# A change to a kernel

A Trainium2 kernel in raw Bass for eight cores. Each change is traced through the code before it is run; then its result is given, and at the end why.

## The inputs

From the reference program:

~~~python
kernel_name = 'mk_sandwich_d1_jaxref_1024_b598ff'
def setup_inputs(seed: int = 0):
    np.random.seed(seed)
    _w = jnp.asarray
    def _L0_attn_setup():
        import jax, jax.numpy as jnp
        import numpy as np
        B, N, E, H = (8, 2048, 1024, 16)
        D = E // H
        key = jax.random.key(seed)
        kx, kw1, kb1, kw2, kb2 = jax.random.split(key, 5)
        scale = 0.02
        return {'x': jax.random.normal(kx, (B, N, E), dtype=jnp.float32), 'Wqkv': jax.random.normal(kw1, (3 * E, E), dtype=jnp.float32) * scale, 'bqkv': jax.random.normal(kb1, (3 * E,), dtype=jnp.float32) * scale, 'Wo': jax.random.normal(kw2, (E, E), dtype=jnp.float32) * scale, 'bo': jax.random.normal(kb2, (E,), dtype=jnp.float32) * scale}
    _L0_attn_in = _L0_attn_setup()
    def _L0_ffn_setup():
        import jax, jax.numpy as jnp
        import numpy as np
        EPS = 1e-05
        def rmsnorm(x):
            return x * jax.lax.rsqrt(jnp.mean(x * x, axis=-1, keepdims=True) + EPS)
        def act_quant(x):
            scale = 127.0 / jnp.clip(jnp.max(jnp.abs(x), axis=-1, keepdims=True), 1e-05)
            q = jnp.clip(jnp.round(x * scale), -128.0, 127.0) / scale
            return x + jax.lax.stop_gradient(q - x)
        def weight_quant(w):
            scale = 1.0 / jnp.clip(jnp.mean(jnp.abs(w)), 1e-05)
            q = jnp.clip(jnp.round(w * scale), -1.0, 1.0) / scale
            return w + jax.lax.stop_gradient(q - w)
        def bitlinear(x, w, b):
            xq = act_quant(rmsnorm(x))
            wq = weight_quant(w)
            return jnp.einsum('bsd,fd->bsf', xq, wq) + b
        key = jax.random.key(seed)
        k0, k1, k2 = jax.random.split(key, 3)
        B, S, D, F = (2, 8192, 1024, 4096)
        x = jax.random.normal(k0, (B, S, D), dtype=jnp.float32)
        w1 = jax.random.normal(k1, (F, D), dtype=jnp.float32) * (1.0 / np.sqrt(D))
        b1 = jnp.zeros((F,), dtype=jnp.float32)
        w2 = jax.random.normal(k2, (D, F), dtype=jnp.float32) * (1.0 / np.sqrt(F))
        b2 = jnp.zeros((D,), dtype=jnp.float32)
        return {'x': x, 'w1': w1, 'b1': b1, 'w2': w2, 'b2': b2}
    _L0_ffn_in = _L0_ffn_setup()
    _d = {
        "L0_attn_x": _L0_attn_in["x"],
        "L0_attn_Wqkv": _L0_attn_in["Wqkv"],
        "L0_attn_bqkv": _L0_attn_in["bqkv"],
        "L0_attn_Wo": _L0_attn_in["Wo"],
        "L0_attn_bo": _L0_attn_in["bo"],
        "L0_ffn_w1": _L0_ffn_in["w1"],
        "L0_ffn_b1": _L0_ffn_in["b1"],
        "L0_ffn_w2": _L0_ffn_in["w2"],
        "L0_ffn_b2": _L0_ffn_in["b2"],
    }
    _x0 = _d["L0_attn_x"]
    _d["L0_attn_x"] = jax.random.normal(jax.random.fold_in(jax.random.key(seed), 1), (8, 8192, 1024), dtype=_x0.dtype)
    del _x0
    return _d
~~~

## The kernel

This version passes the check below. Parts that the changes do not touch are left out, as marked.

~~~python
import numpy as np
import ml_dtypes
from contextlib import ExitStack
import concourse.bass as bass
import concourse.mybir as mybir
from concourse.bass_utils import run_bass_kernel_spmd
F32 = mybir.dt.float32
F16 = mybir.dt.float16
BF16 = mybir.dt.bfloat16
FP8 = mybir.dt.float8e4
AX = mybir.AxisListType.X
ALU = mybir.AluOpType
ACT = mybir.ActivationFunctionType
E, H, D, FF = 1024, 16, 64, 4096
EPS = 1e-5
MAGIC = 1536.0
NST = 16
MEAN_SLOT = 25
LAG_V, LAG_S, LAG_O = 2, 4, 5
class Own:
    def __init__(self, eng, sem):
        self.eng, self.sem, self.n = eng, sem, 0
    def done(self, ins):
        self.n += 1
        ins.then_inc(self.sem, 1)
    def wait(self):
        self.eng.wait_ge(self.sem, self.n)
def build_program(nst=NST, mean_slot=MEAN_SLOT):
    s_len = 512 * nst
    nt = 4 * nst
# ... lines 31 to 33 left out
    def ext(name, shape, dt=F32):
        return nc.dram_tensor(name, shape, dt, kind="ExternalInput").ap()
# ... lines 36 to 42 left out
    db1 = ext("b1", [1, FF])
    dw2 = ext("w2T", [FF, E])
    db2 = ext("b2", [1, E])
    dqm = ext("qmask", [8, 128], BF16)
    dkm = ext("kmask", [8, 128], BF16)
    did = ext("ident", [128, 128], BF16)
    dout = nc.dram_tensor("out", [s_len, E], F32, kind="ExternalOutput").ap()
    vscr = nc.dram_tensor("vscr", [nt, 2, 64, E], BF16, kind="Internal").ap()
    oscr = nc.dram_tensor("oscr", [nst, 128, 8, 16, 32], BF16, kind="Internal").ap()
    w1scr = nc.dram_tensor("w1scr", [128, 4 * FF], BF16, kind="Internal").ap()
    w2scr = nc.dram_tensor("w2scr", [128, 16 * E], BF16, kind="Internal").ap()
    with ExitStack() as ctx:
        def tile(stack, name, shape, dt=F32):
            return stack.enter_context(nc.sbuf_tensor(name, shape, dt))
        nhalf = tile(ctx, "nhalf", [128, 4])
        idb = tile(ctx, "idb", [128, 128], BF16)
        mmag = tile(ctx, "mmag", [128, 1])
        pmag = tile(ctx, "pmag", [128, 1])
        m192 = tile(ctx, "m192", [128, 1])
        p192 = tile(ctx, "p192", [128, 1])
        wtot = tile(ctx, "wtot", [128, 2])
        wmean = tile(ctx, "wmean", [128, 2])
        wsc = tile(ctx, "wsc", [128, 2])
        wm127 = tile(ctx, "wm127", [128, 2])
        bny = tile(ctx, "bny", [128, 12])
        bnz = tile(ctx, "bnz", [128, 12])
        bnf = tile(ctx, "bnf", [128, 12])
        gm = tile(ctx, "gm", [128, 4])
        mvy = [tile(ctx, "mvy%d" % i, [128, 2]) for i in range(2)]
        mvz = [tile(ctx, "mvz%d" % i, [128, 2]) for i in range(2)]
        mvf = [tile(ctx, "mvf%d" % i, [128, 2]) for i in range(2)]
        cy = [tile(ctx, "cy%d" % i, [128, 1]) for i in range(6)]
        k2 = [tile(ctx, "k2_%d" % i, [128, 1]) for i in range(6)]
        two = tile(ctx, "two", [128, 18])
        ry, rz, ra, rf, rg, ssg, k1, ssh, gca = ([two[:, 2 * n + i:2 * n + i + 1] for i in range(2)] for n in range(9))
        pts = tile(ctx, "pts", [128, 8])
        pt = [pts[:, i:i + 1] for i in range(8)]
        sv = tile(ctx, "sv", [128, 10])
        cf, amx, mcl, rcl, cca, ccb, gmx, gcl, grc = (sv[:, i:i + 1] for i in range(9))
        with ExitStack() as actx:
            xs = [tile(actx, "xs%d" % i, [128, E]) for i in range(4)]
            wst = [tile(actx, "wst%d" % i, [128, 1024]) for i in range(3)]
            wr = tile(actx, "wr", [128, 1024], BF16)
            w8 = [tile(actx, "w8_%d" % i, [128, 1024], FP8) for i in range(2)]
            wq = tile(actx, "wq", [128, 8, 3 * E], BF16)
            tT = [tile(actx, "tT%d" % i, [128, 8, 512], BF16) for i in range(2)]
            tn = [tile(actx, "tn%d" % i, [128, E], BF16) for i in range(2)]
            qT, kT = [None, None], [None, None]
            for i in range(2):
                qT[i] = tile(actx, "qT%d" % i, [72, 64 * 128], BF16)
                kT[i] = tile(actx, "kT%d" % i, [72, 64 * 128], BF16)
            oT = [tile(actx, "oT%d" % i, [128, 8, 16, 32], BF16) for i in range(2)]
            vh = [tile(actx, "vh%d" % i, [128, 16, D], BF16) for i in range(4)]
            vn = [tile(actx, "vn%d" % i, [128, E], BF16) for i in range(2)]
            pT = tile(actx, "pT", [128, 16, 128], BF16)
            bvb = tile(actx, "bvb", [128, E])
            sc = tile(actx, "sc", [128, 16, 32])
            pn = tile(actx, "pn", [128, 16, 32], BF16)
            bqk = tile(actx, "bqk_sb", [128, 16])
            wacc = tile(actx, "wacc", [128, 64])
            bnx = tile(actx, "bnx", [128, 4, 12])
            mvx = tile(actx, "mvx", [128, 4, 2])
            vex = tile(actx, "vex", [128, 4])
# ... lines 106 to 110 left out
        with ExitStack() as bctx:
            wo = tile(bctx, "wo", [128, 8, E], BF16)
            ol = [tile(bctx, "ol%d" % i, [128, 8, 128], BF16) for i in range(3)]
            xb, zb = [None] * 2, [None] * 5
            xb[0] = tile(bctx, "xb0", [128, E])
            bob = tile(bctx, "bob", [128, E])
            uq = tile(bctx, "uq", [128, E], F16)
            w1 = tile(bctx, "w1", [128, 8, FF], FP8)
            yb = tile(bctx, "yb", [128, E])
            zb[0] = tile(bctx, "zb0", [128, E])
            zb[1] = tile(bctx, "zb1", [128, E])
            uT = [tile(bctx, "uT%d" % i, [128, 128, 8], BF16) for i in range(2)]
            ust = tile(bctx, "ust", [128, E], BF16)
            for i in range(2, 5):
                zb[i] = tile(bctx, "zb%d" % i, [128, E])
            xb[1] = tile(bctx, "xb1", [128, E])
            b2b = tile(bctx, "b2b", [128, E])
            b1b = tile(bctx, "b1b", [128, FF])
            hb = tile(bctx, "hb", [128, FF])
            w2 = tile(bctx, "w2", [128, 32, E], FP8)
            gT = [tile(bctx, "gT%d" % i, [128, 128, 32], BF16) for i in range(2)]
            gq = tile(bctx, "gq", [128, FF], F16)
            gsq = tile(bctx, "gsq", [128, FF], BF16)
            fb = [tile(bctx, "fb%d" % i, [128, E]) for i in range(2)]
        with ExitStack() as pa:
            pj = pa.enter_context(nc.psum_tensor("pj", [128, 3, 512], F32))
            pX = pa.enter_context(nc.psum_tensor("pX", [128, 8, 128], BF16))
            pS = pa.enter_context(nc.psum_tensor("pS", [128, 2, 512], F32))
            pO = pa.enter_context(nc.psum_tensor("pO", [128, 2, 512], F32))
        with ExitStack() as pb:
            pY = pb.enter_context(nc.psum_tensor("pY", [128, E], F32))
            pH = pb.enter_context(nc.psum_tensor("pH", [128, 2, 1024], F32))
            pF = pb.enter_context(nc.psum_tensor("pF", [128, E], F32))
        names = ["wqL%d" % i for i in range(6)]
        names += ["xF%d" % i for i in range(4)] + ["xL%d" % i for i in range(4)] + ["wL%d" % i for i in range(3)]
        names += ["idL", "vW0", "vW1", "w8S0", "w8S1", "cL", "woL", "mskL", "ptZ"]
        names += ["vR%d" % i for i in range(4)]
        names += ["mvR", "rsR", "tNm", "tX", "tE", "uqT", "uC", "uLs", "uLp", "pjR", "qkE", "vE", "sR", "dS", "eP", "nD", "tD", "avR",
                  "oE", "oF", "aA", "totR", "meanR", "mS", "wrR", "w8R", "onesR"]
        names += ["gcR", "gqT", "gQ"] + ["gL%d" % i for i in range(4)] + ["w1L", "w2L", "boL", "b1L", "b2L"] + ["oL%d" % i for i in range(3)]
        names += ["xbL0", "xbL1", "oSt0", "oSt1", "oStZ", "fRh"]
        names += ["yR", "hR", "fR", "yE", "hE", "fE", "gE", "zE", "dY", "dZ", "dF", "aZ", "sQ", "uR", "gR",
                  "oR", "pRy", "pRz", "pRg", "pRf", "vO", "gO", "sO"]
        SM = {}
        for name in names:
            SM[name] = ctx.enter_context(nc.semaphore(name))
        def w_src(q):
            if q < 32:
                r0 = 256 * (q // 8) + q // 4 % 2
                return dw1[r0:r0 + 255:2, 1024 * (q % 4):1024 * (q % 4) + 1024]
            r0 = 256 * ((q - 32) // 2) + q % 2
            return dw2[r0:r0 + 255:2, :]
        def w_dst(q):
            if q < 32:
                return w1scr[:, 512 * q:512 * q + 512]
            return w2scr[:, 512 * (q - 32):512 * (q - 32) + 512]
        def rows_out(j):
            r0 = 32 * (j // 4)
            return dout.rearrange("(h r) e -> h r e", h=16)[4 * (j % 4):4 * (j % 4) + 4, r0:r0 + 32, :]
        def x_pair(T):
            return dx[128 * T:128 * T + 128, :].rearrange("(r c p) e -> p c r e", r=8, c=8)
        def sync_prog(sp):
            def write_v(T):
                sp.wait_ge(SM["vE"], 2 * T + 2)
                for l in range(2):
                    sp.dma_start(out=vscr[T, l], in_=vn[T % 2][l:128:2, :]
                                 ).then_inc(SM["vW%d" % (T % 2)], 16)
            def read_v(T):
                sp.wait_ge(SM["vW%d" % (T % 2)], 32 * (T // 2 + 1))
                if T >= 4:
                    sp.wait_ge(SM["avR"], T - 3)
                for l in range(2):
                    sp.dma_start(out=vh[T % 4][l:128:2], in_=vscr[T, l].rearrange("(g t) (h d) -> (t h) g d", t=4, d=D)
                                 ).then_inc(SM["vR%d" % (T % 4)], 16)
            def flush_o(hb):
                sp.wait_ge(SM["oE"], 4 * hb + 4)
                sp.dma_start(out=oscr[hb], in_=oT[hb % 2][:]).then_inc(SM["oF"], 16)
# ... lines 188 to 193 left out
            def rows(t, j):
                r0 = 32 * (j // 4)
                return t.rearrange("(h r) e -> h r e", h=16)[4 * (j % 4):4 * (j % 4) + 4, r0:r0 + 32, :]
            def load_o(j):
                if j >= 3:
                    sp.wait_ge(SM["yR"], j - 2)
                sp.dma_start(out=ol[j % 3][:], in_=oscr[j // 4, :, :, 4 * (j % 4):4 * (j % 4) + 4, :].rearrange("p c h r -> p c (h r)")
                             ).then_inc(SM["oL%d" % (j % 3)], 16)
            def load_xb(j):
                if j >= 2:
                    sp.wait_ge(SM["zE"], j - 1)
                sp.dma_start(out=xb[j % 2][:], in_=rows(dx, j)).then_inc(SM["xbL%d" % (j % 2)], 16)
# ... lines 206 to 209 left out
            for s in range(nt + LAG_O):
                if 1 <= s <= nt:
                    write_v(s - 1)
                if 0 <= s - LAG_V < nt:
                    read_v(s - LAG_V)
                if s >= LAG_O + 4 and (s - LAG_O) % 4 == 0:
                    flush_o((s - LAG_O) // 4 - 1)
                if s == nt - 1:
# ... lines 218 to 245 left out
            def move_u(y):
                sp.wait_ge(SM["uqT"], y + 1)
                if y >= 2:
                    sp.wait_ge(SM["hR"], 4 * (y - 1))
                for b in range(4):
                    for j in range(2):
                        sp.dma_start(out=uT[y % 2][32 * b:32 * b + 32, 32 * j:32 * j + 32, :],
                                     in_=ust[32 * j:32 * j + 32, 256 * b:256 * b + 256]).then_inc(SM["uLs"], 16)
            for it in range(nt + 3):
                if it + 2 < nt:
                    load_xb(it + 2)
                if it + 3 < nt:
                    load_o(it + 3)
                q = it - 1
                if 0 <= q < nt:
                    if q == 0:
                        sp.wait_ge(SM["oF"], 16 * nst)
                    if q >= 2:
                        sp.wait_ge(SM["fR"], q - 1)
                    for b in range(4):
                        sp.wait_ge(SM["gqT"], 4 * q + b + 1)
                        for j in range(4 if q < nt - 1 else 2):
                            sp.dma_start(out=gT[q % 2][32 * b:32 * b + 32, 32 * j:32 * j + 32, :],
                                         in_=gsq[32 * j:32 * j + 32, 1024 * b:1024 * b + 1024]
                                         ).then_inc(SM["gL%d" % j], 16)
                if it + 1 < nt:
                    move_u(it + 1)
                a = it - 3
                if 0 <= a < nt - 1:
                    sp.wait_ge(SM["oR"], a + 1)
                    sp.dma_start(out=rows(dout, a), in_=fb[a % 2][:]).then_inc(SM["oSt%d" % (a % 2)], 16)
            for half in range(2):
                sp.wait_ge(SM["oR"], nt + half)
                for h in range(2):
                    sp.dma_start(out=rows(dout, nt - 1)[h, :, 512 * half:512 * half + 512],
                                 in_=fb[(nt - 1) % 2][32 * h:32 * h + 32, 512 * half:512 * half + 512]
                                 ).then_inc(SM["oStZ"], 16)
            sp.wait_ge(SM["oSt0"], 8 * nt)
            sp.wait_ge(SM["oSt1"], 8 * nt - 16)
            sp.wait_ge(SM["oStZ"], 128)
        def pool_prog(g):
            own = Own(g, SM["gO"])
            own.done(g.memset(nhalf[:], -0.5))
            def rstd(T):
                i = T % 4
                g.wait_ge(SM["mvR"], T + 1)
                own.done(g.tensor_scalar(vex[:, i:i + 1], mvx[:, i, 1:2], EPS, None, ALU.add))
                own.wait()
                g.tensor_tensor(rsx[:, i:i + 1], vex[:, i:i + 1], nhalf[:, 0:1], ALU.pow).then_inc(SM["rsR"], 1)
            def load_x(T):
                g.wait_ge(SM["tNm"], T - 3)
                for p in range(2):
                    g.dma_start(out=xs[T % 4][64 * p:64 * p + 64, :], in_=x_pair(T)[p]).then_inc(SM["xL%d" % (T % 4)], 16)
            def load_wq(c):
                g.dma_start(out=wq[:, :, 512 * c:512 * c + 512],
                            in_=dwq[:, 512 * c:512 * c + 512].rearrange("(a p) f -> p a f", p=128)
                            ).then_inc(SM["wqL%d" % c], 16)
            for c in (0, 4, 5, 1, 2, 3):
                load_wq(c)
            for T in range(4):
                rstd(T)
            for mt, src in ((qT[0], dqm), (kT[0], dkm), (qT[1], dqm), (kT[1], dkm)):
                g.dma_start(out=mt[64:72, :].rearrange("p (g q) -> p g q", g=64),
                            in_=src[:, None, :].broadcast_to([8, 64, 128])).then_inc(SM["mskL"], 16)
            for T in range(4, nt):
                rstd(T)
                if T >= 5 and T + 3 < nt:
                    load_x(T + 3)
            g.wait_ge(SM["tNm"], nt)
            g.dma_start(out=wo[:], in_=dwo.rearrange("(a p) f -> p a f", p=128)).then_inc(SM["woL"], 16)
            nh = nhalf[:, 0:1]
            for it in range(-1, nt + 3):
                a, b, y = it - 3, it, it + 1
                if 0 <= a < nt:
                    g.wait_ge(SM["dF"], a + 1)
                    own.done(g.tensor_scalar(pt[0][:], mvf[a % 2][:, 1:2], EPS, None, ALU.add))
                    own.wait()
                    g.tensor_tensor(rf[a % 2][:], pt[0][:], nh, ALU.pow).then_inc(SM["pRf"], 1)
                if y < nt:
                    g.wait_ge(SM["dY"], y + 1)
                    own.done(g.tensor_scalar(pt[1][:], mvy[y % 2][:, 1:2], EPS, None, ALU.add))
                    own.wait()
                    g.tensor_tensor(ry[y % 2][:], pt[1][:], nh, ALU.pow).then_inc(SM["pRy"], 1)
                    g.wait_ge(SM["dZ"], y + 1)
                    own.done(g.tensor_scalar(pt[2][:], mvz[y % 2][:, 1:2], EPS, None, ALU.add))
                    own.wait()
                    own.done(g.tensor_tensor(rz[y % 2][:], pt[2][:], nh, ALU.pow))
                    own.wait()
                    own.done(g.tensor_tensor(pt[3][:], mvz[y % 2][:, 1:2], rz[y % 2][:], ALU.mult))
                    own.wait()
                    own.done(g.tensor_tensor(pt[4][:], pt[3][:], rz[y % 2][:], ALU.mult))
                    own.wait()
                    own.done(g.tensor_scalar(pt[5][:], pt[4][:], EPS, None, ALU.add))
                    own.wait()
                    own.done(g.tensor_tensor(pt[6][:], pt[5][:], nh, ALU.pow))
                    own.wait()
                    g.tensor_tensor(ra[y % 2][:], pt[6][:], rz[y % 2][:], ALU.mult).then_inc(SM["pRz"], 1)
                    g.wait_ge(SM["uqT"], y + 1)
                    if y >= 2:
# ... lines 345 to 349 left out
                if 0 <= b < nt:
                    g.wait_ge(SM["sQ"], 2 * b + 2)
                    own.done(g.tensor_scalar(pt[7][:], ssg[b % 2][:], ssh[b % 2][:], EPS, ALU.add, ALU.add))
                    own.wait()
                    g.tensor_tensor(rg[b % 2][:], pt[7][:], nh, ALU.pow).then_inc(SM["pRg"], 1)
        def tensor_prog(t):
            def turn(T):
                t.wait_ge(SM["tNm"], T + 1)
                if T >= 1:
                    t.wait_ge(SM["tE"], T)
                for et in range(8):
                    ins = t.transpose(pX[:, et, :], tn[T % 2][:, 128 * et:128 * et + 128], idb[:])
                ins.then_inc(SM["tX"], 1)
            def bank_free(n):
                if n >= 3:
                    s, u = divmod(n - 3, 6)
                    if u < 4:
                        t.wait_ge(SM["qkE"], 4 * s + u + 1)
                    else:
                        t.wait_ge(SM["vE"], 2 * s + u - 3)
            def proj_qk(s, u):
# ... lines 371 to 373 left out
                if k == 0:
                    t.wait_ge(SM["tE"], 4 * st + 4)
                if st == 0 and u == 0:
                    t.wait_ge(SM["wqL%d" % i], 16)
                bank_free(n)
# ... lines 379 to 382 left out
            def proj_v(s, half):
                st, i = divmod(s, 4)
                n = 6 * s + 4 + half
                if s == 0:
                    t.wait_ge(SM["wqL%d" % (4 + half)], 16)
                bank_free(n)
                for et in range(8):
                    ins = t.matmul(pj[:, n % 3, :], tT[st % 2][:, et, 128 * i:128 * i + 128],
                                   wq[:, et, 2 * E + 512 * half:2 * E + 512 * half + 512],
                                   start=(et == 0), stop=(et == 7))
                ins.then_inc(SM["pjR"], 1)
# ... lines 394 to 408 left out
            def attend(T):
                t.wait_ge(SM["tD"], T + 1)
                t.wait_ge(SM["vR%d" % (T % 4)], 32 * (T // 4 + 1))
                t.wait_ge(SM["oE"], T)
                for c in range(8):
                    for p in range(2):
                        g = 8 * p + c
                        ins = t.matmul(pO[64 * p:64 * p + 64, c // 4, 128 * (c % 4):128 * (c % 4) + 128],
                                       vh[T % 4][:, g, :], pT[:, g, :], start=True, stop=True)
                ins.then_inc(SM["avR"], 1)
            def proj_y(y):
                t.wait_ge(SM["oL%d" % (y % 3)], 16 * (y // 3 + 1))
                if y >= 1:
                    t.wait_ge(SM["yE"], y)
                for half in range(2):
                    for et in range(8):
                        ins = t.matmul(pY[:, 512 * half:512 * half + 512], ol[y % 3][:, et, :],
                                       wo[:, et, 512 * half:512 * half + 512],
                                       start=(et == 0), stop=(et == 7))
                ins.then_inc(SM["yR"], 1)
# ... lines 429 to 460 left out
            t.wait_ge(SM["dS"], nt)
            for it in range(nt + 3):
                b, c = it, it - 2
                for ch in range(4):
                    if 0 <= b < nt:
# ... lines 466 to 478 left out
                    if 0 <= c < nt:
# ... lines 480 to 486 left out
                        if c == nt - 1:
# ... lines 488 to 492 left out
                            if ch == 1:
                                ins.then_inc(SM["fRh"], 1)
                            if ch == 3:
                                ins.then_inc(SM["fR"], 1)
# ... lines 497 to 502 left out
                        if ch == 3:
                            ins.then_inc(SM["fR"], 1)
                if it + 2 < nt:
                    proj_y(it + 2)
        def scalar_prog(s):
            own = Own(s, SM["sO"])
            def evac_qk(sl, u):
# ... lines 510 to 513 left out
                if n == 0:
                    s.wait_ge(SM["cL"], 32)
                if k == 0 and st >= 2:
                    s.wait_ge(SM["sR"], 4 * (st - 1))
                dst = (qT if k < 8 else kT)[st % 2]
                view = dst[0:64, :].rearrange("p (n h l) -> p n h l", h=16, l=2)
                h0 = 2 * (k % 8)
                src = pj[:, n % 3, :].rearrange("p (n l) -> p n l", l=2)
                s.activation(view[:, :, h0, :], src[0:64], ACT.Identity, bias=bqk[0:64, k:k + 1])
                s.activation(view[:, :, h0 + 1, :], src[64:128], ACT.Identity,
                             bias=bqk[64:128, k:k + 1]).then_inc(SM["qkE"], 1)
            def expo(T):
                s.wait_ge(SM["dS"], T + 1)
                s.activation(sc[:], sc[:], ACT.Exp, scale=0.03125).then_inc(SM["eP"], 1)
            def load_w(q):
                s.dma_start(out=wst[q % 3][:], in_=w_src(q % 64)).then_inc(SM["wL%d" % (q % 3)], 16)
            def prep(q):
# ... lines 531 to 540 left out
                else:
# ... lines 542 to 544 left out
                        s.wait_ge(SM["aA"], 64)
                    else:
                        s.wait_ge(SM["w8R"], k)
                        s.dma_start(out=w_dst(k - 1), in_=w8[(k - 1) % 2][:].bitcast(BF16)).then_inc(SM["w8S%d" % ((k - 1) % 2)], 16)
                    s.activation(wr[:], wst[q % 3][:], ACT.Identity, bias=p192[:, 0:1],
                                 scale=wsc[:, col:col + 1]).then_inc(SM["wrR"], 1)
                    s.wait_ge(SM["wrR"], k + 1)
                    if k >= 2:
                        s.wait_ge(SM["w8S%d" % (k % 2)], 16 * (k // 2))
                    s.activation(w8[k % 2][:], wr[:], ACT.Sign, bias=m192[:, 0:1],
                                 saturate=False).then_inc(SM["w8R"], 1)
                    if k == 63:
                        s.wait_ge(SM["w8R"], 64)
                        s.dma_start(out=w_dst(63), in_=w8[1][:].bitcast(BF16)).then_inc(SM["w8S1"], 16)
                if q + 2 < 128:
                    load_w(q + 2)
            def evac_t(T):
                s.wait_ge(SM["tX"], T + 1)
                if T >= 8 and T % 4 == 0:
                    s.wait_ge(SM["pjR"], 24 * (T // 4 - 1))
                s.activation(tT[(T // 4) % 2][:, :, 128 * (T % 4):128 * (T % 4) + 128], pX[:],
                             ACT.Copy).then_inc(SM["tE"], 1)
            def center_u(y):
                s.wait_ge(SM["uLs"], 128 * (y + 1))
                s.wait_ge(SM["uLp"], 128 * (y + 1))
                s.activation(uT[y % 2][:], uT[y % 2][:].bitcast(F16), ACT.Identity,
                             bias=mmag[:, 0:1]).then_inc(SM["uC"], 1)
            def center_g(q, j):
                s.wait_ge(SM["gL%d" % j], 64 * (q + 1))
                part = gT[q % 2][:, 32 * j:32 * j + 32, :]
                s.activation(part, part.bitcast(F16), ACT.Identity, bias=mmag[:, 0:1]).then_inc(SM["gQ"], 1)
            def square(b, lo, hi, acc):
                s.wait_ge(SM["gE"], 4 * b + hi // 1024)
                if b >= 1:
                    s.wait_ge(SM["gqT"], 4 * b)
                s.activation(gq[:, lo:hi].bitcast(BF16), hb[:, lo:hi], ACT.Square, scale=1.0 / 64.0,
                             accum_out=acc[:]).then_inc(SM["sQ"], 1)
            def quant_g(b, j):
                if j == 0:
                    s.wait_ge(SM["sQ"], 2 * b + 2)
                    s.wait_ge(SM["gcR"], b + 1)
                src = hb[:].rearrange("p (k b f) -> p k b f", b=4, f=64)[:, :, j, :]
                dst = gq[:].rearrange("p (k b f) -> p k b f", b=4, f=64)[:, :, j, :]
                s.activation(dst, src, ACT.Identity, bias=pmag[:, 0:1],
                             scale=gca[b % 2][:, 0:1]).then_inc(SM["gR"], 1)
            def abs_z(y):
                s.wait_ge(SM["dZ"], y + 1)
                s.activation(yb[:], zb[y % 5][:], ACT.Abs, bias=mvz[y % 2][:, 0:1],
                             scale=-1.0).then_inc(SM["aZ"], 1)
            def evac_o(T):
                hb2, i = divmod(T, 4)
                s.wait_ge(SM["avR"], T + 1)
                if i == 0:
                    s.wait_ge(SM["oF"], 16 * (hb2 - 1))
                for bank in range(2):
                    dst = oT[hb2 % 2][:, 4 * bank:4 * bank + 4, :, 8 * i:8 * i + 8]
                    for l in range(2):
                        ins = s.activation(dst[:, :, :, l::2].rearrange("p c h t -> p c t h"),
                                           pO[:, bank, :].rearrange("p (c t h l) -> p c t h l", c=4, t=4, l=2)[:, :, :, :, l],
                                           ACT.Copy)
                ins.then_inc(SM["oE"], 1)
            def preps(sl):
                if sl < mean_slot:
                    return min(64, 3 * max(sl - 3, 0))
                return 64 + min(64, 64 * (sl - mean_slot) // (nt - 1 - mean_slot))
            for T in range(4):
                evac_t(T)
            for sl in range(nt + LAG_O):
                todo = list(range(preps(sl), preps(sl + 1)))
                if 0 <= sl - LAG_S < nt:
                    expo(sl - LAG_S)
                if nt <= sl < nt + LAG_O:
                    evac_o(sl - LAG_O)
                if sl == nt + 1:
                    abs_z(0)
                if sl == nt + LAG_O - 1:
                    center_u(0)
                for u in range(4):
                    if sl < nt:
                        evac_qk(sl, u)
                    if u == 1 and sl + 4 < nt:
                        evac_t(sl + 4)
                    if u == 0 and len(todo) > 2:
                        prep(todo.pop(0))
                for q in todo:
                    prep(q)
            s.wait_ge(SM["avR"], nt)
            s.wait_ge(SM["vW0"], 16 * nt)
            s.wait_ge(SM["vW1"], 16 * nt)
            for it in range(nt + 3):
                b, y, q = it, it + 1, it - 1
                for c in range(4):
                    if 0 <= b < nt:
                        s.wait_ge(SM["hE"], 4 * b + c + 1)
                        s.activation(hb[:, 1024 * c:1024 * c + 1024], hb[:, 1024 * c:1024 * c + 1024],
                                     ACT.Gelu).then_inc(SM["gE"], 1)
                    if c == 0 and y < nt:
                        abs_z(y)
                    if c == 2 and 0 <= b < nt:
                        square(b, 0, 2048, ssg[b % 2])
                    if 0 <= q < nt and c == 2:
                        center_g(q, 0)
                        center_g(q, 1)
                    if 0 <= q < nt and c == 3:
                        center_g(q, 2)
                if 0 <= b < nt:
                    square(b, 2048, FF, ssh[b % 2])
                if y < nt:
                    center_u(y)
                if 0 <= q < nt:
                    center_g(q, 3)
                if 0 <= b < nt:
                    for j in range(4):
                        quant_g(b, j)
                if b == nt - 1:
                    for j in range(4):
                        s.wait_ge(SM["gqT"], 4 * b + j + 1)
                        for i in range(2, 4):
                            s.dma_start(out=gT[b % 2][32 * j:32 * j + 32, 32 * i:32 * i + 32, :],
                                        in_=gsq[32 * i:32 * i + 32, 1024 * j:1024 * j + 1024]
                                        ).then_inc(SM["gL%d" % i], 16)
            for half in range(2):
                s.wait_ge(SM["oR"], nt + half)
                for h in range(2, 4):
                    s.dma_start(out=rows_out(nt - 1)[h, :, 512 * half:512 * half + 512],
                                in_=fb[(nt - 1) % 2][32 * h:32 * h + 32, 512 * half:512 * half + 512]
                                ).then_inc(SM["oStZ"], 16)
        def vector_prog(v):
            own = Own(v, SM["vO"])
            own.done(v.memset(ones[:], 1.0))
            own.done(v.memset(m192[:], -192.0))
            own.done(v.memset(p192[:], 192.0))
            own.done(v.memset(mmag[:], -MAGIC))
            own.done(v.memset(pmag[:], MAGIC))
            own.done(v.memset(pT[:], 0.0))
            def ln_stats(T):
                i = T % 4
                if T < 8:
                    v.wait_ge(SM["xF%d" % i], 32 * (T // 4 + 1))
                else:
                    v.wait_ge(SM["xL%d" % i], 32 * (T // 4 - 1))
                own.done(v.bn_stats(bnx[:, i, 0:6], xs[i][:, 0:512]))
                own.done(v.bn_stats(bnx[:, i, 6:12], xs[i][:, 512:1024]))
                own.wait()
                v.bn_aggr(mvx[:, i, :], bnx[:, i, :]).then_inc(SM["mvR"], 1)
            def ln_norm(T):
                i = T % 4
                v.wait_ge(SM["rsR"], T + 1)
                if T >= 2:
                    v.wait_ge(SM["tX"], T - 1)
                v.tensor_scalar(tn[T % 2][:], xs[i][:], mvx[:, i, 0:1], rsx[:, i:i + 1],
                                ALU.subtract, ALU.mult).then_inc(SM["tNm"], 1)
            def evac_v(T, half):
                n = 6 * T + 4 + half
                v.wait_ge(SM["pjR"], n + 1)
                if T == 0 and half == 0:
                    v.wait_ge(SM["cL"], 32)
                if half == 0 and T >= 2:
                    v.wait_ge(SM["vW%d" % (T % 2)], 32 * (T // 2))
                v.tensor_tensor(vn[T % 2][:, 512 * half:512 * half + 512], pj[:, n % 3, :],
                                bvb[:, 512 * half:512 * half + 512], ALU.add).then_inc(SM["vE"], 1)
            def soft_a(T):
                v.wait_ge(SM["sR"], T + 1)
                raw = pS[:, T % 2, :].rearrange("p (g k) -> p g k", k=32)
                own.done(v.tensor_reduce(smx[:], raw, AX, ALU.max))
                own.wait()
                if T >= 1:
                    v.wait_ge(SM["nD"], T)
                v.tensor_tensor(sc[:], raw, smx[:, :, None].broadcast_to([128, 16, 32]),
                                ALU.subtract).then_inc(SM["dS"], 1)
            def soft_b(T):
                v.wait_ge(SM["eP"], T + 1)
                own.done(v.tensor_reduce(ssum[:], sc[:], AX, ALU.add))
                own.wait()
                own.done(v.reciprocal(srec[:], ssum[:]))
# ... lines 720 to 722 left out
                v.tensor_tensor(pn[:], sc[:],
                                srec[:, :, None].broadcast_to([128, 16, 32]), ALU.mult).then_inc(SM["nD"], 1)
                v.wait_ge(SM["nD"], T + 1)
                if T >= 1:
# ... lines 727 to 730 left out
            def evac_o(T):
                hb, i = divmod(T, 4)
                v.wait_ge(SM["avR"], T + 1)
                if i == 0 and hb >= 2:
                    v.wait_ge(SM["oF"], 16 * (hb - 1))
                for bank in range(2):
                    dst = oT[hb % 2][:, 4 * bank:4 * bank + 4, :, 8 * i:8 * i + 8]
                    ins = v.tensor_copy(dst.rearrange("p c h (t l) -> p c t h l", l=2),
                                        pO[:, bank, :].rearrange("p (c t h l) -> p c t h l", c=4, t=4, l=2))
                ins.then_inc(SM["oE"], 1)
            def f_evac(a):
                v.wait_ge(SM["fR"], a + 1)
                if a == 0:
                    v.wait_ge(SM["b2L"], 16)
                if a >= 2:
                    v.wait_ge(SM["oSt%d" % (a % 2)], 16 * (a // 2))
                v.scalar_tensor_tensor(fb[a % 2][:], pF[:], k2[a % 6][:, 0:1], b2b[:],
                                       ALU.mult, ALU.add).then_inc(SM["fE"], 1)
                v.wait_ge(SM["fE"], a + 1)
                own.done(v.bn_stats(bnf[:, 0:6], fb[a % 2][:, 0:512]))
                own.done(v.bn_stats(bnf[:, 6:12], fb[a % 2][:, 512:1024]))
                own.wait()
                v.bn_aggr(mvf[a % 2][:], bnf[:]).then_inc(SM["dF"], 1)
            def f_last(a):
                f, m, r = fb[a % 2], mvf[a % 2], rf[a % 2]
                v.wait_ge(SM["oSt%d" % (a % 2)], 16 * (a // 2))
                for half in range(2):
                    v.wait_ge(SM["fRh" if half == 0 else "fR"], 1 if half == 0 else a + 1)
                    cols = slice(512 * half, 512 * half + 512)
                    own.done(v.scalar_tensor_tensor(f[:, cols], pF[:, cols], k2[a % 6][:, 0:1], b2b[:, cols],
                                                    ALU.mult, ALU.add))
                    own.wait()
                    own.done(v.bn_stats(bnf[:, 6 * half:6 * half + 6], f[:, cols]))
                own.wait()
                v.bn_aggr(m[:], bnf[:]).then_inc(SM["dF"], 1)
                v.wait_ge(SM["pRf"], a + 1)
                own.done(v.scalar_tensor_tensor(cf[:], m[:, 0:1], r[:, 0:1], cy[a % 6][:], ALU.mult, ALU.add))
                for half in range(2):
                    cols = slice(512 * half, 512 * half + 512)
                    own.done(v.scalar_tensor_tensor(f[:, cols], f[:, cols], r[:, 0:1], zb[a % 5][:, cols],
                                                    ALU.mult, ALU.add))
                    own.wait()
                    v.tensor_scalar(f[:, cols], f[:, cols], cf[:, 0:1], None, ALU.subtract).then_inc(SM["oR"], 1)
            def y_add(y):
                v.wait_ge(SM["yR"], y + 1)
                if y >= 1:
                    v.wait_ge(SM["aZ"], y)
                v.tensor_tensor(yb[:], pY[:], bob[:], ALU.add).then_inc(SM["yE"], 1)
                v.wait_ge(SM["yE"], y + 1)
                own.done(v.bn_stats(bny[:, 0:6], yb[:, 0:512]))
                own.done(v.bn_stats(bny[:, 6:12], yb[:, 512:1024]))
                own.wait()
                v.bn_aggr(mvy[y % 2][:], bny[:]).then_inc(SM["dY"], 1)
            def out_row(a):
                v.wait_ge(SM["pRf"], a + 1)
                own.done(v.scalar_tensor_tensor(cf[:], mvf[a % 2][:, 0:1], rf[a % 2][:, 0:1], cy[a % 6][:],
                                                ALU.mult, ALU.add))
                own.done(v.scalar_tensor_tensor(fb[a % 2][:], fb[a % 2][:], rf[a % 2][:, 0:1], zb[a % 5][:],
                                                ALU.mult, ALU.add))
                own.wait()
                v.tensor_scalar(fb[a % 2][:], fb[a % 2][:], cf[:, 0:1], None,
                                ALU.subtract).then_inc(SM["oR"], 1)
            def z_row(y):
                v.wait_ge(SM["pRy"], y + 1)
                v.wait_ge(SM["xbL%d" % (y % 2)], 16 * (y // 2 + 1))
                own.done(v.tensor_tensor(cy[y % 6][:], mvy[y % 2][:, 0:1], ry[y % 2][:], ALU.mult))
                v.scalar_tensor_tensor(zb[y % 5][:], yb[:], ry[y % 2][:, 0:1], xb[y % 2][:],
                                       ALU.mult, ALU.add).then_inc(SM["zE"], 1)
            def z_stats(y):
                v.wait_ge(SM["zE"], y + 1)
                own.done(v.bn_stats(bnz[:, 0:6], zb[y % 5][:, 0:512]))
                own.done(v.bn_stats(bnz[:, 6:12], zb[y % 5][:, 512:1024]))
                own.wait()
                v.bn_aggr(mvz[y % 2][:], bnz[:]).then_inc(SM["dZ"], 1)
            def u_quant(y):
                v.wait_ge(SM["aZ"], y + 1)
                own.done(v.tensor_reduce(amx[:], yb[:], AX, ALU.max))
                own.wait()
                v.wait_ge(SM["pRz"], y + 1)
                own.done(v.tensor_scalar(mcl[:], amx[:], ra[y % 2][:, 0:1], 1e-5, ALU.mult, ALU.max))
                own.wait()
                own.done(v.reciprocal(rcl[:], mcl[:]))
                own.done(v.tensor_scalar(k1[y % 2][:], mcl[:], wm127[:, 0:1], None, ALU.mult))
                own.wait()
                own.done(v.scalar_tensor_tensor(cca[:], ra[y % 2][:], 127.0, rcl[:], ALU.mult, ALU.mult))
                own.wait()
                own.done(v.scalar_tensor_tensor(ccb[:], mvz[y % 2][:, 0:1], -1.0, cca[:], ALU.mult, ALU.mult))
                own.wait()
                own.done(v.tensor_scalar(ccb[:], ccb[:], MAGIC, None, ALU.add))
                own.wait()
                if y >= 1:
                    v.wait_ge(SM["uqT"], y)
                v.tensor_scalar(uq[:], zb[y % 5][:], cca[:, 0:1], ccb[:, 0:1],
                                ALU.mult, ALU.add).then_inc(SM["uR"], 1)
            def u_turn(y):
                v.wait_ge(SM["uR"], y + 1)
                if y >= 1:
                    v.wait_ge(SM["uLs"], 128 * y)
                    v.wait_ge(SM["uLp"], 128 * y)
                v.transpose(ust[:].bitcast(F32).rearrange("p (b t k) -> p b k t", b=4, t=32),
                            uq[:].bitcast(F32).rearrange("p (k b i) -> p b k i", b=4, i=32)).then_inc(SM["uqT"], 1)
            def h_evac(b, c):
                n = 4 * b + c
                v.wait_ge(SM["hR"], n + 1)
                if n == 0:
                    v.wait_ge(SM["b1L"], 16)
                if c == 0 and b >= 1:
                    v.wait_ge(SM["gR"], 4 * b)
                v.scalar_tensor_tensor(hb[:, 1024 * c:1024 * c + 1024], pH[:, n % 2, :], k1[b % 2][:, 0:1],
                                       b1b[:, 1024 * c:1024 * c + 1024], ALU.mult, ALU.add).then_inc(SM["hE"], 1)
            def g_max(b, c):
                v.wait_ge(SM["gE"], 4 * b + c + 1)
                own.done(v.tensor_reduce(gm[:, c:c + 1], hb[:, 1024 * c:1024 * c + 1024], AX, ALU.max,
                                         apply_absolute_value=True))
            def g_scale(b):
                own.wait()
                own.done(v.tensor_reduce(gmx[:], gm[:], AX, ALU.max))
                own.wait()
                v.wait_ge(SM["pRg"], b + 1)
                own.done(v.tensor_scalar(gcl[:], gmx[:], rg[b % 2][:, 0:1], 1e-5, ALU.mult, ALU.max))
                own.wait()
                own.done(v.reciprocal(grc[:], gcl[:]))
                own.done(v.tensor_scalar(k2[b % 6][:], gcl[:], wm127[:, 1:2], None, ALU.mult))
                own.wait()
                v.scalar_tensor_tensor(gca[b % 2][:], rg[b % 2][:], 127.0, grc[:],
                                       ALU.mult, ALU.mult).then_inc(SM["gcR"], 1)
            def g_turn(b, j):
                v.wait_ge(SM["gR"], 4 * b + j + 1)
                if j == 0 and b >= 1:
                    for i in range(4):
                        v.wait_ge(SM["gL%d" % i], 64 * b)
                v.transpose(gsq[:].bitcast(F32).rearrange("p (b t k) -> p b k t", b=4, t=32)[:, j],
                            gq[:].bitcast(F32).rearrange("p (k b i) -> p b k i", b=4, i=32)[:, j]
                            ).then_inc(SM["gqT"], 1)
# ... lines 865 to 871 left out
            for s in range(nt + LAG_O):
                if s == mean_slot:
                    v.wait_ge(SM["aA"], 64)
                    own.done(v.tensor_reduce(wtot[:, 0:1], wacc[:, 0:32], AX, ALU.add))
                    v.tensor_reduce(wtot[:, 1:2], wacc[:, 32:64], AX, ALU.add).then_inc(SM["totR"], 1)
                    v.wait_ge(SM["meanR"], 1)
                    own.done(v.tensor_scalar(wmean[:], pO[:, 0, 0:2], 1.0 / (FF * E), 1e-5, ALU.mult, ALU.max))
                    own.wait()
                    own.done(v.tensor_scalar(wm127[:], wmean[:], 1.0 / 127.0, None, ALU.mult))
                    v.reciprocal(wsc[:], wmean[:]).then_inc(SM["mS"], 1)
                if 1 <= s <= nt:
# ... lines 883 to 910 left out
            v.wait_ge(SM["vE"], 2 * nt)
            for it in range(nt + 3):
                a, b, y = it - 3, it, it + 1
                if 0 <= a < nt - 1:
                    f_evac(a)
                if 0 <= it - 1 < nt:
                    g_scale(it - 1)
                if 2 <= y < nt:
                    y_add(y)
                if 0 <= it - 1 < nt:
                    g_turn(it - 1, 0)
                    g_turn(it - 1, 1)
                if 0 <= b < nt:
                    h_evac(b, 0)
                if y < nt:
                    z_row(y)
                    z_stats(y)
                if 0 <= it - 1 < nt:
                    g_turn(it - 1, 2)
                    g_turn(it - 1, 3)
                if 0 <= b < nt:
                    g_max(b, 0)
# ... lines 933 to 953 left out
def _masks():
    q = np.zeros((8, 128), dtype=ml_dtypes.bfloat16)
    k = np.zeros((8, 128), dtype=ml_dtypes.bfloat16)
    for c in range(8):
        own = (np.arange(128) // 32 * 2 + np.arange(128) % 2) == c
        q[c, own] = 1
        k[c, :] = -1e15
        k[c, own] = 0
    return q, k
def layout(Wqkv, bqkv, Wo, bo, w1, b1, w2, b2):
    f = lambda a: np.ascontiguousarray(np.asarray(a, np.float32))
    qm, km = _masks()
    bqkv = f(bqkv)
    return dict(
        wqT=f(np.asarray(Wqkv).T), bqk=f(bqkv[:2 * E].reshape(16, 128).T), bv=f(bqkv[2 * E:].reshape(1, -1)),
        ident=np.eye(128, dtype=ml_dtypes.bfloat16),
        woT=f(np.asarray(Wo).T), bo=f(bo).reshape(1, -1), w1T=f(np.asarray(w1).T), b1=f(b1).reshape(1, -1),
        w2T=f(np.asarray(w2).T), b2=f(b2).reshape(1, -1), qmask=qm, kmask=km)
def kernel(L0_attn_x, L0_attn_Wqkv, L0_attn_bqkv, L0_attn_Wo, L0_attn_bo,
           L0_ffn_w1, L0_ffn_b1, L0_ffn_w2, L0_ffn_b2):
    x = np.ascontiguousarray(np.asarray(L0_attn_x, dtype=np.float32))
    nc = build_program()
    base = layout(L0_attn_Wqkv, L0_attn_bqkv, L0_attn_Wo, L0_attn_bo,
                  L0_ffn_w1, L0_ffn_b1, L0_ffn_w2, L0_ffn_b2)
    in_maps = [dict(base, x=np.ascontiguousarray(x[c])) for c in range(8)]
    res = run_bass_kernel_spmd(nc, in_maps, core_ids=list(range(8)))
    return np.stack([np.asarray(r["out"], dtype=np.float32) for r in res.results], axis=0)
~~~

## The check

Each version is built for the chip and then run in the instruction-level simulator with its race detector on. The run must end, and the outputs must be finite and agree with the reference within bounds. A version can fail by a data race, a semaphore race, a deadlock, NaN or inf, wrong values, a read of memory that it has not written, or a refusal by the build. The simulator fills memory that was never written with NaN and refuses most reads of bytes that still belong to an earlier tile. The race detector takes semaphore waits and drains, with what follows from them, as order. Queue order serves between TensorE's matmuls and transposes, except in the row-tile case below; on another engine it does not order a compute instruction's write after an earlier compute instruction's read, whatever the distance. It also counts as data races, when nothing orders them, two engines on one PSUM bank and 32-partition quadrant, reads included; two matmuls from different row tiles of one tiling mode into one bank and quadrant; and two Pool instructions in which different Q7 cores both read or both write the same 16 partitions, the cores being counted from each operand's start partition. A wait on an engine's compute instruction covers its earlier compute instructions. Most reads of SBUF or PSUM bytes last written under another tensor's name are refused, padding included.

## Change 1, to the kernel above

~~~diff
--- before.py
+++ after.py
@@ -71,6 +71,7 @@
         mvy = [tile(ctx, "mvy%d" % i, [128, 2]) for i in range(2)]
         mvz = [tile(ctx, "mvz%d" % i, [128, 2]) for i in range(2)]
         mvf = [tile(ctx, "mvf%d" % i, [128, 2]) for i in range(2)]
+        ncf = [tile(ctx, "ncf%d" % i, [128, 1]) for i in range(2)]
         cy = [tile(ctx, "cy%d" % i, [128, 1]) for i in range(6)]
         k2 = [tile(ctx, "k2_%d" % i, [128, 1]) for i in range(6)]
         two = tile(ctx, "two", [128, 18])
@@ -148,7 +149,7 @@
         names += ["mvR", "rsR", "tNm", "tX", "tE", "uqT", "uC", "uLs", "uLp", "pjR", "qkE", "vE", "sR", "dS", "eP", "nD", "tD", "avR",
                   "oE", "oF", "aA", "totR", "meanR", "mS", "wrR", "w8R", "onesR"]
         names += ["gcR", "gqT", "gQ"] + ["gL%d" % i for i in range(4)] + ["w1L", "w2L", "boL", "b1L", "b2L"] + ["oL%d" % i for i in range(3)]
-        names += ["xbL0", "xbL1", "oSt0", "oSt1", "oStZ", "fRh"]
+        names += ["oA", "xbL0", "xbL1", "oSt0", "oSt1", "oStZ", "fRh"]
         names += ["yR", "hR", "fR", "yE", "hE", "fE", "gE", "zE", "dY", "dZ", "dF", "aZ", "sQ", "uR", "gR",
                   "oR", "pRy", "pRz", "pRg", "pRf", "vO", "gO", "sO"]
         SM = {}
@@ -573,6 +574,9 @@
                 s.wait_ge(SM["gL%d" % j], 64 * (q + 1))
                 part = gT[q % 2][:, 32 * j:32 * j + 32, :]
                 s.activation(part, part.bitcast(F16), ACT.Identity, bias=mmag[:, 0:1]).then_inc(SM["gQ"], 1)
+            def out_last(a):
+                s.wait_ge(SM["oA"], a + 1)
+                s.activation(fb[a % 2][:], fb[a % 2][:], ACT.Identity, bias=ncf[a % 2][:, 0:1]).then_inc(SM["oR"], 1)
             def square(b, lo, hi, acc):
                 s.wait_ge(SM["gE"], 4 * b + hi // 1024)
                 if b >= 1:
@@ -642,6 +646,10 @@
                         abs_z(y)
                     if c == 2 and 0 <= b < nt:
                         square(b, 0, 2048, ssg[b % 2])
+                    if c == 1 and 0 <= it - 3 < nt - 1:
+                        out_last(it - 3)
+                    if c == 2 and y < nt:
+                        center_u(y)
                     if 0 <= q < nt and c == 2:
                         center_g(q, 0)
                         center_g(q, 1)
@@ -649,8 +657,6 @@
                         center_g(q, 2)
                 if 0 <= b < nt:
                     square(b, 2048, FF, ssh[b % 2])
-                if y < nt:
-                    center_u(y)
                 if 0 <= q < nt:
                     center_g(q, 3)
                 if 0 <= b < nt:
@@ -785,11 +791,13 @@
                 v.wait_ge(SM["pRf"], a + 1)
                 own.done(v.scalar_tensor_tensor(cf[:], mvf[a % 2][:, 0:1], rf[a % 2][:, 0:1], cy[a % 6][:],
                                                 ALU.mult, ALU.add))
-                own.done(v.scalar_tensor_tensor(fb[a % 2][:], fb[a % 2][:], rf[a % 2][:, 0:1], zb[a % 5][:],
-                                                ALU.mult, ALU.add))
-                own.wait()
-                v.tensor_scalar(fb[a % 2][:], fb[a % 2][:], cf[:, 0:1], None,
-                                ALU.subtract).then_inc(SM["oR"], 1)
+                own.wait()
+                if a >= 2:
+                    v.wait_ge(SM["oR"], a - 1)
+                own.done(v.tensor_scalar(ncf[a % 2][:], cf[:], -1.0, None, ALU.mult))
+                own.wait()
+                v.scalar_tensor_tensor(fb[a % 2][:], fb[a % 2][:], rf[a % 2][:, 0:1], zb[a % 5][:],
+                                       ALU.mult, ALU.add).then_inc(SM["oA"], 1)
             def z_row(y):
                 v.wait_ge(SM["pRy"], y + 1)
                 v.wait_ge(SM["xbL%d" % (y % 2)], 16 * (y // 2 + 1))
~~~

### Trace

1. The diff, hunk by hunk.
 - H1 adds SBUF tensors `ncf0`, `ncf1`, [128,1] F32 each.
 - H2 adds semaphore `oA`.
 - H3 adds `out_last(a)` on ScalarE: it waits `oA`, rewrites `fb[a % 2]` in place with bias `ncf[a % 2]`, and increments `oR`.
 - H4 issues `out_last(it-3)` at c == 1 for a from 0 to nt-2, and `center_u(y)` at c == 2.
 - H5 deletes the later `center_u(y)`, which followed the second `square`.
 - H6 changes VectorE's `out_row`: it now makes `ncf`, writes `fb` and increments `oA`. It no longer subtracts and no longer increments `oR`.

2. H1 and H2. Growth is 8 bytes per partition before padding, and one semaphore is added to a list of roughly a hundred. The Trainium skill's overview gives 256 semaphores per core, of which some are reserved. `ncf` is written by `own.done(v.tensor_scalar(ncf[a % 2][:], cf[:], -1.0, None, ALU.mult))` before any read. Closed.

3. H3 operands. ACTIVATE with Identity, an SBUF input and output and a [128,1] bias pointer is legal. The arithmetic is (fb·r + z) + (-cf), the old subtraction. Does ScalarE see complete data? The `oA` increment sits on the `fb` write, and the `ncf` write was drained by `own.wait()` before that. The wait `oA >= a+1` covers both. For a = 0 the wait is 1, for a = 30 it is 31, for a = 62 it is 63; only VectorE's `out_row` increments `oA`. Closed.

4. H6 on VectorE. Is `cf` complete before it is read? The added `own.wait()` after its write closes that. Can `ncf[a % 2]` be overwritten while ScalarE reads it? For a = 2, `v.wait_ge(SM["oR"], a - 1)` waits oR >= 1, which is `out_last(0)`. For a = 3 it is 2; for a = 62 it is 61, which is `out_last(60)`. Up to there every increment comes from ScalarE in order. Closed.

5. The `fb` stt no longer passes through `own`. Does anything protect `zb[a % 5]`, which this stt reads and `z_row(a+5)` overwrites? `out_row(a)` runs at it = a+3 and `z_row(a+5)` at it = a+4. Between them `f_evac(a+1)`, for a+1 < nt-1, contains an `own.wait()` on later VectorE instructions, and a wait on an engine's compute instruction covers its earlier compute instructions. The last `z_row`, y = 63 at it = 62, has a = 58 and the same waits. Closed.

6. Is `fb[a % 2]` reused safely? `f_evac(a)` for a >= 2 waits `oSt` to 16*(a//2), the store of a-2, and that store waits `oR >= a-1`. For a = 2 this is oR >= 1, the ScalarE rewrite of row 0. Closed while ScalarE alone raises `oR`.

7. Can the early `out_last` at c == 1 block ScalarE for ever? Its chain is `f_evac(it-3)` → `dF` → Pool's `pRf` → `out_row`. `f_evac` stands at the head of VectorE's iteration and Pool serves `a` first. The call site of `out_row` lies in the left-out lines of the vector loop, so its place relative to `g_max(b, 2)` cannot be checked. Gelu of chunks 0 and 1 is issued before `out_last`, so a place ahead of that reduction is satisfiable. No cycle follows from printed lines.

8. Can `center_u(y)` at c == 2 block? It needs `uLs` and `uLp` at 128*(y+1). On SP, `move_u(it+1)` follows the `gT` copies of q = it-1, which need `gqT` to 4q+4. VectorE issues `g_turn(it-1, 3)` before `g_max(b, 0)`, and its inputs come from ScalarE's `quant_g` one iteration earlier. `hR >= 4*(y-1)` is 4*it, all of row it-1. The call of `u_turn` is left out, and part of Pool's copy as well. `abs_z(y)` was issued at c == 0, and Gelu 0 to 2 precede the wait. No printed cycle. Its data waits are unchanged.

9. The last rows, with nt = 64. `out_last` covers a = 0..62, giving 63 increments of `oR` by ScalarE. Row 63 goes through `f_last`, which is unchanged and still ends each half with `v.tensor_scalar(f[:, cols], ...).then_inc(SM["oR"], 1)`. So `oR` now has two producers: ScalarE for 1..63 and VectorE for the final two. Before the change one engine raised all of them. Is the handover ordered?

10. `out_row(62)` on VectorE is at it = 65, with wait oR >= 61. `out_last(62)` on ScalarE is at it = 65, after oA >= 63. `f_last(63)` on VectorE comes after it = 66. What does `f_last(63)` wait for?
 - `oSt1 >= 16*31`: the odd rows through a = 61. It reaches `out_last(61)`, not 62.
 - `fRh >= 1` and `fR >= 64`: TensorE's product for row 63. That needs `center_g(63, j)`, issued by ScalarE at it = 64, before `out_last(62)`.
 - `pRf >= 64`: Pool, following `dF` from `f_last` itself.
 - `own` waits: VectorE only.
 None of them reaches completion of `out_last(62)`. The engines run independently, as the Trainium skill's big-picture page states, so VectorE need not be behind ScalarE here.

11. Which waits are affected? For a = 62, SP executes `sp.wait_ge(SM["oR"], a + 1)`, that is 63. The intended set is ScalarE's 63 increments. With `out_last(62)` still pending, 62 from ScalarE plus the first from `f_last(63)` also make 63. SP would then store `fb[0]` while ScalarE rewrites it. The next wait, oR >= 64, can likewise be met by 62 + 2 with half 1 standing in, and ScalarE's own tail `s.wait_ge(SM["oR"], nt + half)` has the same ambiguity, since issue of `out_last(62)` is not its completion.

12. Does timing help? Normally `out_last(62)` is far ahead, because ScalarE has little else at it = 65 and `f_last` has several stt, statistics and a Pool round trip to do. So values would probably come out right. That is not an order: two engines increment one semaphore with no wait between them, and a wait of 63 can be met by different increments. The possible data race on `fb[0]` is a consequence of that wait's ambiguity.

13. Weighing. Space, operands, `ncf`, `zb` and the row-to-row reuse close. The moved `center_u` and the `out_row` call site depend partly on left-out lines and show no cycle. The fault met from printed lines is the `oR` handover at rows 62 and 63, independent of schedule as a missing order. The forecast is a semaphore race on `oR`, ahead of a data race on the same store.

Verdict before the run: it fails with a semaphore race (chance of passing: 10 in 100).

### Result

The version failed with a semaphore race.

~~~text
SemaphoreRace: DVE (I-37138) increments semaphore 194:oR from 63 to 64 and is not ordered after SP (I-2906)'s wait for it >= 63, which can be met by Activation (I-29064) (incremented it to 63) and also by this update: on hardware the wait may pass after either.
~~~

## Trying a fix

Steps 10 and 11 found it: DVE's I-37138, `f_last(63)`'s first increment, is unordered against Activation's I-29064, `out_last(62)`, so SP's wait for 63 is ambiguous. `f_last` must wait for `oR >= a` before its increments; that one place also cures both engines' tail waits.

~~~diff
--- before.py
+++ after.py
@@ -772,4 +772,5 @@
                 v.wait_ge(SM["pRf"], a + 1)
                 own.done(v.scalar_tensor_tensor(cf[:], m[:, 0:1], r[:, 0:1], cy[a % 6][:], ALU.mult, ALU.add))
+                v.wait_ge(SM["oR"], a)
                 for half in range(2):
                     cols = slice(512 * half, 512 * half + 512)
~~~

With a = 63, VectorE cannot raise `oR` until all 63 ScalarE increments have landed, so 64 and 65 belong to it alone. `out_last(62)` needs only `oA >= 63`, raised by `out_row(62)`, which likely precedes `f_last(63)` in VectorE's left-out lines; no cycle then follows. No space or semaphore is added. The remaining risk is a fault elsewhere in the change, such as the earlier `center_u`, that this message hid. Chance of passing: 90 in 100.

The patched version passed the check.

The run confirms that one wait in `f_last` suffices and that no deadlock hid behind the race; the patched version was not run on a chip. It cures the fault and keeps the whole change. It gives up the overlap of `out_last(62)` with the last row's final writes; a wait just before the first `tensor_scalar` would hold back less. `out_row`'s place ahead of `f_last` was a guess at left-out lines, and the moved `center_u` was not tested alone.

## Why change 1 failed

The rule comes from the message and the settled reading of waits: here, where every increment of `oR` is 1, an increment that a wait did not count must be ordered after the wait or after the increments that it counted. Before change 1 VectorE alone raised `oR`, in order.

A chip can be harmed: the Trainium skill's big-picture page calls the engines independent processors, so if ScalarE is late SP may store `fb[0]` before its bias is added. Neither version was run on a chip.

The trace in hindsight. Steps 9 to 11 decided it, and they hold.

Steps 5 and 10 place `out_row` and `f_last` by iteration although their call sites are left out; step 7 says so for `out_row`. Step 8 likewise rests partly on unseen `u_turn` and Pool lines. The patched version keeps those hunks, so the doubts on deadlock and on `zb` and `ncf` reuse are settled for the simulator.

The possible early store of `fb[0]` is absent from the patched version: both engines still raise `oR`, but VectorE's two increments come after ScalarE's 63.

To carry over. When a change moves some of a semaphore's increments to another engine, list every `then_inc` on that semaphore and check that each increment which a wait does not count is ordered after that wait, or after the increments which that wait counts, above all at the special-cased last row.
